# A change to a kernel

A Trainium2 kernel in raw Bass. Each change is traced through the code before it is run; then its result is given, and at the end why.

## The inputs

From the reference program:

~~~python
kernel_name = 'mk_macaron_d1_jaxref_r8_54efab'
_drawn_inputs = setup_inputs
def setup_inputs(seed: int=0):
    np.random.seed(seed)
    _w = jnp.asarray
    def _L0_attn_setup():
        import jax, jax.numpy as jnp
        import numpy as np
        B, S, D, H = (2, 256, 128, 16)
        HD = D // H
        def _rope_cos_sin(seq_len, head_dim, base=10000.0):
            i = jnp.arange(head_dim // 2, dtype=jnp.float32)
            theta = base ** (-2.0 * i / head_dim)
            m = jnp.arange(seq_len, dtype=jnp.float32)
            ang = jnp.outer(m, theta)
            return (jnp.cos(ang), jnp.sin(ang))
        def _apply_rope(x, cos, sin):
            xr = x[..., 0::2]
            xi = x[..., 1::2]
            c = cos[None, :, None, :]
            s = sin[None, :, None, :]
            out_r = xr * c - xi * s
            out_i = xr * s + xi * c
            return jnp.stack([out_r, out_i], axis=-1).reshape(x.shape)
        key = jax.random.key(seed)
        ks = jax.random.split(key, 7)
        sc = 1.0 / np.sqrt(D)
        return {'x': jax.random.normal(ks[0], (B, S, D), dtype=jnp.float32), 'wq_w': jax.random.normal(ks[1], (D, D), dtype=jnp.float32) * sc, 'wq_b': jax.random.normal(ks[2], (D,), dtype=jnp.float32) * 0.01, 'wk_w': jax.random.normal(ks[3], (D, D), dtype=jnp.float32) * sc, 'wk_b': jax.random.normal(ks[4], (D,), dtype=jnp.float32) * 0.01, 'wv_w': jax.random.normal(ks[5], (D, D), dtype=jnp.float32) * sc, 'wv_b': jax.random.normal(ks[6], (D,), dtype=jnp.float32) * 0.01}
    _L0_attn_in = _L0_attn_setup()
    def _L0_ffn_setup():
        import jax, jax.numpy as jnp
        import numpy as np
        key = jax.random.key(seed)
        k1, k2, k3, k4 = jax.random.split(key, 4)
        B, T, M = (4, 256, 128)
        E, F = (16, 512)
        x = jax.random.normal(k1, (B, T, M), dtype=jnp.float32) * 0.02
        Wg = jax.random.normal(k2, (M, E), dtype=jnp.float32) * 0.02
        w1 = jax.random.normal(k3, (E, M, F), dtype=jnp.float32) * 0.02
        w2 = jax.random.normal(k4, (E, F, M), dtype=jnp.float32) * 0.02
        return {'x': x, 'Wg': Wg, 'w1': w1, 'w2': w2}
    _L0_ffn_in = _L0_ffn_setup()
    _d = {'L0_attn_x': _L0_attn_in['x'], 'L0_attn_wq_w': _L0_attn_in['wq_w'], 'L0_attn_wq_b': _L0_attn_in['wq_b'], 'L0_attn_wk_w': _L0_attn_in['wk_w'], 'L0_attn_wk_b': _L0_attn_in['wk_b'], 'L0_attn_wv_w': _L0_attn_in['wv_w'], 'L0_attn_wv_b': _L0_attn_in['wv_b'], 'L0_ffn_Wg': _L0_ffn_in['Wg'], 'L0_ffn_w1': _L0_ffn_in['w1'], 'L0_ffn_w2': _L0_ffn_in['w2']}
    _x0 = _d['L0_attn_x']
    _d['L0_attn_x'] = jax.random.normal(jax.random.fold_in(jax.random.key(seed), 1), (8, 512, 128), dtype=_x0.dtype)
    del _x0
    return _d
def setup_inputs(seed=0):
    import zlib
    import numpy as np
    out = dict(_drawn_inputs(seed))
    spreads = {}
    factors = {'L0_attn_wq_b': 8.0,
     'L0_attn_wk_b': 8.0,
     'L0_attn_wv_b': 5.327,
     'L0_ffn_Wg': 8.0,
     'L0_ffn_w1': 8.0,
     'L0_ffn_w2': 8.0}
    for name, (base, spread) in spreads.items():
        noise = np.random.default_rng([zlib.crc32(name.encode()), seed]).standard_normal(out[name].shape)
        drawn = base * np.exp(spread * noise) if base else spread * noise
        out[name] = jnp.asarray(drawn.astype(out[name].dtype))
    for name, factor in factors.items():
        out[name] = (out[name] * factor).astype(out[name].dtype)
    return out
~~~

## The kernel

This version passes the check below. Parts that the changes do not touch are left out, as marked.

~~~python
from contextlib import ExitStack
import concourse.bass as bass
from concourse import mybir
ALU = mybir.AluOpType
ACT = mybir.ActivationFunctionType
AX = mybir.AxisListType
F32 = mybir.dt.float32
BF16 = mybir.dt.bfloat16
I32 = mybir.dt.int32
U32 = mybir.dt.uint32
P = 128
BATCH, SEQ, D = 8, 512, 128
TOKENS = BATCH * SEQ
TT = SEQ // P
EXPERTS, HID = 16, 512
CAP = TOKENS // EXPERTS
ST = CAP // P
FC = HID // P
ROW = D + 2 + EXPERTS
LOGITS = D + 2
EPS = 1e-5
NOWHERE = 1 << 20
UNROLL = 4
class Steps:
    def __init__(self, eng, sem, start=0):
        self.eng, self.sem, self.start, self.n = eng, sem, start, 0
# ... lines 27 to 31 left out
STAGES = 2
# ... lines 33 to 37 left out
HEADS, HEAD_DIM = 16, 8
QUADS = HEADS // 4
# ... lines 40 to 44 left out
PART_SLOTS = (((0, 2, 1), (3, 5, 2), (4, 4, 1)),
# ... lines 46 to 49 left out
ALL_QUADS = BATCH * QUADS
# ... lines 51 to 58 left out
def macaron_block_kernel(nc, x, wq_t, wk_t, wv_t, qk_bias, v_bias, wg, w1, w2, rope, identity, count_mats,
                         expert_iota, token_number, out):
    SCALE = 1.0 / float(HEAD_DIM) ** 0.5
    with ExitStack() as ctx:
        def sb(name, shape, dt):
            return ctx.enter_context(nc.sbuf_tensor(name, shape, dt))
        def sem(name):
            return ctx.enter_context(nc.semaphore(name))
# ... lines 67 to 76 left out
        w2_sb = sb("w2_sb", [P, EXPERTS, FC, D], F32)
        w1_ring = sb("w1_ring", [P, UNROLL, HID], F32)
        empty = sb("empty", [P, ROW], F32)
        stage = sb("stage", [P, STAGES, TT, ROW], F32)
        xn_t = sb("xn_t", [P, 2, SEQ], F32)
        minus_half = sb("minus_half", [P, TT], F32)
        top = sb("top", [P, TT], F32)
        tied = sb("tied", [P, TT, EXPERTS], F32)
        first = sb("first", [P, TT], F32)
# ... lines 86 to 109 left out
        group_base = sb("group_base", [P, GROUP], F32)
# ... lines 111 to 116 left out
        token_tile = sb("token_tile", [P, ST, EXPERTS], F32)
        token_of = sb("token_of", [P, ST, EXPERTS], I32)
        slot_rows = sb("slot_rows", [P, UNROLL, ST, ROW], F32)
# ... lines 120 to 127 stand in the diff
        slot_exp = sb("slot_exp", [P, 2, ST, EXPERTS], F32)
        slot_sum = sb("slot_sum", [P, ST], F32)
        slot_inverse = sb("slot_inverse", [P, ST], F32)
        slot_weight = sb("slot_weight", [P, ST], F32)
        psum = ctx.enter_context(nc.psum_tensor("psum", [P, 8, 512], F32))
# ... lines 133 to 151 left out
        all_first_ready = sem("all_first_ready")
# ... lines 153 to 161 left out
        row_step = sem("row_step")
# ... lines 163 to 169 left out
        y_row_ready = sem("y_row_ready")
# ... lines 171 to 176 left out
        dispatched = [sem(f"dispatched{s}") for s in range(STAGES)]
# ... lines 178 to 196 left out
        slot_moments_ready = sem("slot_moments_ready")
        slot_rstd_ready = sem("slot_rstd_ready")
# ... lines 199 to 201 left out
        hidden_placed = sem("hidden_placed")
        slot_exp_ready = sem("slot_exp_ready")
        weight_step = sem("weight_step")
        hidden_ready = sem("hidden_ready")
        y_placed = sem("y_placed")
        y_used = sem("y_used")
# ... lines 208 to 213 left out
        x1_rows = sb("x1_rows", [P, 4, TT, D], F32)
# ... lines 215 to 222 left out
        turned = sb("turned", [P, 2, SEQ], F32)
        parts = sb("parts", [P, 2, 3, SEQ], BF16)
        v_flat = sb("v_flat", [P, 3, TT, D], F32)
        v_ring = sb("v_ring", [P, QUADS, TT, 4, 32], F32)
        q_ring = sb("q_ring", [P, QUADS, 2, SEQ], BF16)
        k_ring = sb("k_ring", [P, QUADS, 2, SEQ], BF16)
# ... lines 229 to 237 left out
        attended = sb("attended", [P, TT, D], F32)
# ... lines 239 to 267 left out
        quad_loaded = [sem(f"quad_loaded{g}") for g in range(QUADS)]
# ... lines 269 to 281 left out
        o_turned = sem("o_turned")
        weight_ready = sem("weight_ready")
# ... lines 284 to 289 stand in the diff
            for _ in range(count):
                nc.tensor.matmul(psum[:, bank, 0:2 * P], counters[:, 0, :], counters[:, :, :].rearrange("p a b -> p (a b)"),
                                 start=True, stop=True)
# ... lines 293 to 296 left out
        def centre_gate(dve):
            dve.wait_ge(wg_mean_placed, 1)
            nc.vector.tensor_tensor(wg_centred[:, :], wg_sb[:, :], psum[:, 7, 0:EXPERTS], ALU.subtract
# ... lines 300 to 302 left out
        def measure_group(dve, g):
# ... lines 304 to 312 left out
            nc.vector.tensor_scalar(all_spread[:, group_tiles(g)], all_moments[:, :, 1], EPS, None, ALU.add
                                    ).then_inc(all_moments_ready, 1)
        def invert_group(pool, g):
            pool.wait_ge(all_moments_ready, g + 1)
            nc.gpsimd.tensor_tensor(all_rstd[:, group_tiles(g)], all_spread[:, group_tiles(g)], all_minus_half[:, :],
                                    ALU.pow).then_inc(all_rstd_ready, 1)
# ... lines 319 to 340 left out
        def choose_group(dve, steps, g):
# ... lines 342 to 347 left out
            nc.vector.tensor_tensor(below_of, logits, group_top[:, :].unsqueeze(2).broadcast_to([P, GROUP, EXPERTS]),
                                    ALU.subtract).then_inc(all_below_ready, 1)
            dve.wait_ge(all_below_ready, g + 1)
            steps.did(nc.vector.scalar_tensor_tensor(group_tied[:, :, :], below_of, 0.0,
                                                     iota_low[:, :].unsqueeze(1).broadcast_to([P, GROUP, EXPERTS]),
                                                     ALU.is_ge, ALU.mult))
# ... lines 354 to 358 left out
            nc.vector.tensor_tensor(group_onehot[:, g % 2, :, :],
                                    iota_low[:, :].unsqueeze(1).broadcast_to([P, GROUP, EXPERTS]),
                                    first_of.unsqueeze(2).broadcast_to([P, GROUP, EXPERTS]),
                                    ALU.is_equal).then_inc(all_onehot_ready, 1)
        def count_group(pe, g):
# ... lines 364 to 369 left out
            for t in range(GROUP - 1):
                nc.tensor.matmul(psum[:, bank, first + (t + 1) * EXPERTS:last], counters[:, 1, :],
                                 group_onehot[:, g % 2, t, :].unsqueeze(1).broadcast_to([P, GROUP - 1 - t, EXPERTS]),
# ... lines 373 to 377 left out
        def place_group(dve, steps, g):
# ... lines 379 to 382 left out
            steps.did(nc.vector.tensor_tensor(group_place[:, :, :], earlier,
                                              carry[:, :].unsqueeze(1).broadcast_to([P, GROUP, EXPERTS]), ALU.add))
            steps.settle()
            nc.vector.tensor_tensor(carry[:, :], total, carry[:, :], ALU.add).then_inc(carried, 1)
            steps.did(nc.vector.tensor_tensor(group_place[:, :, :], group_place[:, :, :], group_onehot[:, g % 2, :, :],
                                              ALU.mult))
            steps.settle()
            dve.wait_ge(carried, g + 1)
            nc.vector.tensor_reduce(all_loc[:, group_tiles(g)], group_place[:, :, :], AX.X, ALU.add
# ... lines 392 to 399 left out
        def scale_group(pool, g):
# ... lines 401 to 404 left out
            nc.gpsimd.tensor_tensor(group_scaled[:, :, :], all_below[:, group_tiles(g), :],
                                    all_rstd[:, group_tiles(g)].unsqueeze(2).broadcast_to([P, GROUP, EXPERTS]), ALU.mult
# ... lines 407 to 412 left out
        def weigh_group(dve, g):
            dve.wait_ge(all_exp_ready, g + 1)
            nc.vector.tensor_reduce(group_sum[:, :], group_exp[:, :, :], AX.X, ALU.add).then_inc(sums_read, 1)
# ... lines 416 to 418 left out
            nc.vector.tensor_scalar(weight_of[:, group_tiles(g)], group_sum[:, :], 0.5, None, ALU.mult
                                    ).then_inc(weights_ready, 1)
        def fill_table_rhs(pool, g):
# ... lines 422 to 425 left out
            nc.gpsimd.tensor_tensor(
                table_rhs[:, g % 2, :, :, :],
                group_onehot[:, g % 2, :, :].unsqueeze(2).broadcast_to([P, GROUP, TABLE, EXPERTS]),
                token_parts[:, group_tiles(g), :].unsqueeze(3).broadcast_to([P, GROUP, TABLE, EXPERTS]), ALU.mult
            ).then_inc(rhs_ready, 1)
# ... lines 431 to 436 stand in the diff
            nc.gpsimd.tensor_scalar(group_over[:, :], all_loc[:, tiles], float(CAP), float(2 * NO_ROW),
                                    ALU.is_ge, ALU.mult).then_inc(row_step, 1)
            pool.wait_ge(row_step, 4 * g + 2)
            nc.gpsimd.tensor_tensor(group_base[:, :], group_base[:, :], all_loc[:, tiles], ALU.add).then_inc(row_step, 1)
            pool.wait_ge(row_step, 4 * g + 3)
            nc.gpsimd.tensor_tensor(group_base[:, :], group_base[:, :], group_over[:, :], ALU.add).then_inc(row_step, 1)
            pool.wait_ge(row_step, 4 * g + 4)
            nc.gpsimd.tensor_scalar(y_row_of[:, tiles], group_base[:, :], float(NO_ROW), None, ALU.min
                                    ).then_inc(y_row_ready, 1)
        def add_to_table(pe, g):
            pe.wait_ge(places_marked, g + 1)
            pe.wait_ge(rhs_ready, g + 1)
            for t in range(GROUP):
                for s in range(ST):
# ... lines 451 to 456 left out
        def read_table(dve):
            table = psum[:, 6, 0:ST * TABLE * EXPERTS].rearrange("p (s i e) -> p s i e", s=ST, i=TABLE)
# ... lines 459 to 461 left out
            nc.vector.scalar_tensor_tensor(token_of[:, :, :], token_tile[:, :, :], float(P), table[:, :, 0, :],
                                           ALU.mult, ALU.add).then_inc(table_ready, 1)
# ... lines 464 to 468 left out
        def keep_below(dve, r, s, bank):
            dve.wait_ge(top_ready, r + 1)
            nc.vector.tensor_tensor(stage[:, s, :, LOGITS:], logits_of(bank),
                                    top[:, :].unsqueeze(2).broadcast_to([P, TT, EXPERTS]), ALU.subtract
                                    ).then_inc(below_ready, 1)
        def mark_tied(eng, unit, r, s):
            eng.wait_ge(below_ready, r + 1)
            unit.tensor_scalar(tied[:, :, :], stage[:, s, :, LOGITS:], 0.0, None, ALU.is_ge).then_inc(tied_step, 1)
            eng.wait_ge(tied_step, r + 1)
            unit.tensor_tensor(tied[:, :, :], tied[:, :, :], iota_low[:, :].unsqueeze(1).broadcast_to([P, TT, EXPERTS]),
                               ALU.mult).then_inc(tied_ready, 1)
# ... lines 480 to 482 left out
        def mark_expert(eng, unit, r):
            eng.wait_ge(first_ready, r + 1)
            unit.tensor_tensor(apart[:, :, :], iota_low[:, :].unsqueeze(1).broadcast_to([P, TT, EXPERTS]),
                               first[:, :].unsqueeze(2).broadcast_to([P, TT, EXPERTS]), ALU.subtract
                               ).then_inc(apart_ready, 1)
            eng.wait_ge(apart_ready, r + 1)
            unit.tensor_scalar(onehot[:, :, :], apart[:, :, :], 0.0, None, ALU.is_equal).then_inc(onehot_ready, 1)
            unit.tensor_scalar(base[:, :], first[:, :], float(EXPERTS), float(CAP), ALU.add, ALU.mult
                               ).then_inc(base_ready, 1)
        def take_places(dve, r, bank):
# ... lines 493 to 495 left out
            nc.vector.tensor_tensor(place[:, :, :], earlier,
                                    carry[:, :].unsqueeze(1).broadcast_to([P, TT, EXPERTS]), ALU.add
                                    ).then_inc(placed, 1)
            dve.wait_ge(placed, r + 1)
            nc.vector.tensor_tensor(carry[:, :], psum[:, bank, 128:128 + EXPERTS], carry[:, :], ALU.add
                                    ).then_inc(carry_ready, 1)
        def mask_places(eng, unit, r):
            eng.wait_ge(placed, r + 1)
            unit.tensor_tensor(place[:, :, :], place[:, :, :], onehot[:, :, :], ALU.mult).then_inc(masked, 1)
        def take_loc(dve, r):
            dve.wait_ge(masked, r + 1)
            nc.vector.tensor_reduce(loc[:, :], place[:, :, :], AX.X, ALU.add).then_inc(loc_ready, 1)
        def aim(eng, unit, r, s, b):
            eng.wait_ge(loc_ready, r + 1)
            unit.tensor_scalar(over[:, :], loc[:, :], float(CAP), float(NOWHERE), ALU.is_ge, ALU.mult)
            eng.wait_ge(base_ready, r + 1)
            unit.tensor_tensor(base[:, :], base[:, :], loc[:, :], ALU.add).then_inc(aim_step, 1)
            unit.tensor_scalar(stage[:, s, :, D + 1], loc[:, :], float(CAP), 0.5, ALU.is_lt, ALU.mult)
            unit.tensor_copy(stage[:, s, :, D].bitcast(I32), numbers[:, b * TT:(b + 1) * TT])
            eng.wait_ge(aim_step, 2 * r + 1)
            unit.tensor_tensor(base[:, :], base[:, :], over[:, :], ALU.add).then_inc(aim_step, 1)
            eng.wait_ge(aim_step, 2 * r + 2)
            unit.tensor_scalar(dest[:, s, :], base[:, :], float(2 * NOWHERE), None, ALU.min).then_inc(route_ready, 1)
        def turn_tokens(pe, r, s, bank):
            pe.wait_ge(x2_ready, r + 1)
            for t in range(TT):
                i = nc.tensor.transpose(psum[:, bank, t * P:(t + 1) * P], stage[:, s, t, 0:D], ident[:, :])
# ... lines 523 to 529 left out
        def count_places(pe, r, bank):
# ... lines 531 to 534 left out
            for t in range(TT - 1):
                nc.tensor.matmul(psum[:, bank, 64 + (t + 1) * EXPERTS:64 + TT * EXPERTS], counters[:, 1, :],
                                 onehot[:, t, :].unsqueeze(1).broadcast_to([P, TT - 1 - t, EXPERTS]),
# ... lines 538 to 545 left out
        def scatter_token_tile(pool, r, s, t):
            if t == 0:
                pool.wait_ge(route_ready, r + 1)
            pool.indirect_dma_start(
                out=slots[:, :],
                out_offset=bass.IndirectOffsetOnAxis(ap=dest[:, s, t:t + 1].bitcast(U32), axis=0),
                in_=stage[:, s, t, :], in_offset=None, bounds_check=TOKENS - 1,
                oob_is_err=False).then_inc(dispatched[s], 16)
# ... lines 554 to 561 left out
        def gather_slots(pool, n):
            k = n % UNROLL
            if n >= UNROLL:
                pool.wait_ge(slot_xn_ready, n - UNROLL + 1)
            for s in range(ST):
                pool.indirect_dma_start(
                    out=slot_rows[:, k, s, 0:D], out_offset=None, in_=x[:, :],
                    in_offset=bass.IndirectOffsetOnAxis(ap=token_of[:, s, n:n + 1].bitcast(U32), axis=0),
                    bounds_check=TOKENS - 1, oob_is_err=False).then_inc(slots_gathered[k], 16)
        def load_slots(sp, n):
            e, k = n % EXPERTS, n % UNROLL
            sp.wait_ge(y_used, n - UNROLL + 1)
            sp.dma_start(slot_rows[:, k, :, :], slots[e * CAP:(e + 1) * CAP, :].rearrange("(s p) c -> p s c", p=P)
                         ).then_inc(slots_loaded[k], 16)
        def wait_slots(dve, n):
            k, turn = n % UNROLL, n % EXPERTS // UNROLL
            if n < EXPERTS:
                dve.wait_ge(slots_gathered[k], 16 * ST * (turn + 1))
            else:
                dve.wait_ge(slots_loaded[k], 16 * (turn + 1))
        def wait_rows(dve, n):
            k, turn = n % UNROLL, n % EXPERTS // UNROLL
            if n >= EXPERTS and turn > 0:
                dve.wait_ge(rows_written[k], 16 * ST * turn)
            elif n >= UNROLL:
                dve.wait_ge(y_written[k], 16 * (turn if n < EXPERTS else EXPERTS // UNROLL))
        def measure_slots(dve, n):
            k = n % UNROLL
            wait_slots(dve, n)
            for s in range(ST):
                i = nc.vector.bn_stats(slot_stats[:, s, :], slot_rows[:, k, s, 0:D])
            i.then_inc(slot_stats_ready, 1)
            dve.wait_ge(slot_stats_ready, 2 * n + 1)
            for s in range(ST):
# ... lines 596 to 643 stand in the diff
            for s in range(ST):
                i = nc.vector.scalar_tensor_tensor(new_rows[:, k, s, 0:D], psum[:, 6 + k % 2, s * D:(s + 1) * D],
                                                   slot_weight[:, s:s + 1], slot_rows[:, k, s, 0:D],
                                                   ALU.mult, ALU.add)
            i.then_inc(y_used, 1)
        def turn_slots(pe, n, k):
            pe.wait_ge(slot_xn_ready, n + 1)
# ... lines 651 to 657 stand in the diff
            for c in range(FC):
                i = nc.tensor.matmul(psum[:, 2 + 2 * (k % 2) + c // 2, (c % 2) * CAP:(c % 2 + 1) * CAP],
                                     w1_ring[:, k, c * P:(c + 1) * P], slot_xn_t[:, k % 2, :],
# ... lines 661 to 666 stand in the diff
                pe.wait_ge(w2_loaded[n // UNROLL], 16)
            pe.wait_ge(hidden_ready, 2 * n + 2)
            if n >= 2:
# ... lines 670 to 676 stand in the diff
                    if s == 0 and c == 0:
                        i.then_inc(w1_used, 1)
            i.then_inc(y_placed, 1)
# ... lines 680 to 691 stand in the diff
            for s in range(ST):
                pool.indirect_dma_start(
                    out=out[:, :],
                    out_offset=bass.IndirectOffsetOnAxis(ap=new_rows[:, k, s, D:D + 1].bitcast(U32), axis=0),
                    in_=new_rows[:, k, s, 0:D], in_offset=None, bounds_check=TOKENS - 1,
                    oob_is_err=False).then_inc(rows_written[k], 16)
        def write_y(sp, n):
            k = n % UNROLL
            sp.wait_ge(y_used, n + 1)
            sp.dma_start(y_rows[n * CAP:(n + 1) * CAP, :].rearrange("(s p) c -> p s c", p=P), new_rows[:, k, :, 0:D]
                         ).then_inc(y_written[k], 16)
# ... lines 703 to 712 stand in the diff
                if n + UNROLL < EXPERTS:
                    gather_slots(pool, n + UNROLL)
                if n in (1, 3, 5, 7):
# ... lines 716 to 724 left out
                if n + 3 < last:
                    invert_slot_deviation(pool, n + 3, (n + 3) % UNROLL)
                scatter_rows(pool, n)
# ... lines 728 to 735 stand in the diff
                expert_out(pe, n, n + 2 < last)
# ... lines 737 to 747 stand in the diff
                if n + 2 < last:
                    keep_slots_turned(act, n + 2, (n + 2) % UNROLL)
                if layer == 1 and n + 2 < last:
# ... lines 751 to 755 left out
                    act.dma_start(y_rows[TOKENS:TOKENS + 1, :], empty[0:1, 0:D]).then_inc(no_row_written, 16)
                    clear_slots(act)
        def dve_experts(dve, layer):
# ... lines 759 to 771 stand in the diff
                        measure_group(dve, (n + 1) // 2)
                    if n in (6, 8, 10, 12):
# ... lines 774 to 793 left out
        def batch_bench(b):
            uses = {}
            for g in range(QUADS):
                if b * QUADS + g + 1 < ALL_QUADS:
                    uses[g * UNITS + SHIFT_AT] = ("shift", b * QUADS + g + 1)
# ... lines 799 to 809 left out
        def bench_order():
            order = [(("turn", 1), 0)] + [(("project", 1, c), (c + 1) % 2) for c in range(4)] + [(("v", 1), 1)]
            order.append((("shift", 0), 0))
            for b in range(BATCH):
                uses = batch_bench(b)
                for g in range(QUADS):
                    q = b * QUADS + g
# ... lines 817 to 825 left out
        def bench_done(what):
# ... lines 827 to 831 left out
            if kind == "sums":
                return (sums_ready, n + 1) if n < ALL_PAIRS - 1 else (attended_ready, ALL_QUADS)
# ... lines 834 to 849 left out
        def load_x1(sp, n):
            if n >= 4:
                sp.wait_ge(x2_ready, n - 3)
            sp.dma_start(x1_rows[:, n % 4, :, :], x[n * SEQ:(n + 1) * SEQ, :].rearrange("(t p) d -> p t d", p=P)
# ... lines 854 to 866 left out
        def gather_first_y(pool):
            pool.wait_ge(no_row_written, 16)
            pool.wait_ge(y_row_ready, GROUPS)
# ... lines 870 to 879 left out
        def add_first_y(dve, n):
            wait_y(dve, n)
            for t in range(TT):
                i = nc.vector.scalar_tensor_tensor(x1_rows[:, n % 4, t, :], prep_y[:, n % 2, t, :],
                                                   weight_of[:, n * TT + t:n * TT + t + 1], x1_rows[:, n % 4, t, :],
                                                   ALU.mult, ALU.add)
            i.then_inc(x1_ready, 1)
        def add_half(dve, h):
# ... lines 888 to 891 left out
            for t in (2 * h, 2 * h + 1):
                i = nc.vector.scalar_tensor_tensor(x1_rows[:, 0, t, :], prep_y[:, 0, t, :], weight_of[:, t:t + 1],
                                                   x1_rows[:, 0, t, :], ALU.mult, ALU.add)
            return i
        def measure_half(dve, steps, h):
# ... lines 897 to 905 left out
            nc.vector.tensor_scalar(prep_spread[:, 2 * h:2 * h + 2], prep_moments[:, 2 * h:2 * h + 2, 1], EPS, None,
                                    ALU.add).then_inc(half_moments_ready, 1)
        def invert_half(pool, h):
            pool.wait_ge(half_moments_ready, h + 1)
            nc.gpsimd.tensor_tensor(prep_rstd[:, 2 * h:2 * h + 2], prep_spread[:, 2 * h:2 * h + 2],
                                    minus_half[:, 0:2], ALU.pow).then_inc(half_rstd_ready, 1)
# ... lines 912 to 929 left out
        def rotate_placed(dve, c, side):
            at = 2 * c + side
            dve.wait_ge(prep_placed, 2 + at)
            nc.vector.scalar_tensor_tensor(proj[:, at, :], psum[:, BENCH["project", 0, at], :], bias_sb[:, at:at + 1],
                                           rope_sb[:, side, :], ALU.add, ALU.mult).then_inc(sides_rotated, 1)
# ... lines 935 to 1010 left out
        def keep_v(act, n):
            act.wait_ge(prep_placed, (n + 1) * PREPARED)
            if n >= 3:
                act.wait_ge(v_filled, (n - 2) * QUADS)
# ... lines 1015 to 1028 left out
        def keep_first_part(eng, copy, n, c):
# ... lines 1030 to 1032 left out
            copy(parts[:, c, 0, :], turned[:, c, :]).then_inc(first_part_ready, 1)
# ... lines 1034 to 1037 left out
        def keep_second_part(eng, copy, n, c):
            eng.wait_ge(rest_ready, n * 2 + (c + 1))
            copy(parts[:, c, 1, :], turned[:, c, :]).then_inc(second_part_ready, 1)
# ... lines 1041 to 1049 left out
        def write_part(eng, n, c, part):
            eng.wait_ge((first_part_ready, second_part_ready, parts_ready)[part], n * 2 + (c + 1))
            first, last, step = PART_SLOTS[c][part]
# ... lines 1053 to 1059 left out
        def load_side(eng, q, c):
            n, g = divmod(q, QUADS)
            eng.wait_ge(parts_written[c], (n + 1) * 16 * PARTS)
            if q >= QUADS:
                eng.wait_ge(scores_placed, (q - QUADS + 1) * UNITS)
# ... lines 1065 to 1073 left out
        def fill_v(pool, q):
            n, g = divmod(q, QUADS)
            pool.wait_ge(prep_kept, kept_before(n + 1))
            if q >= QUADS:
                pool.wait_ge(o_placed, q - QUADS + 1)
            nc.gpsimd.tensor_tensor(
# ... lines 1080 to 1082 left out
                .broadcast_to([P, TT, 4, HEAD_DIM]), ALU.add).then_inc(v_filled, 1)
# ... lines 1084 to 1102 left out
        def split_shift(pool, q):
# ... lines 1104 to 1109 left out
            nc.gpsimd.tensor_tensor(shift_rest[:, :, :], largest, parts_of[:, :, 0, :], ALU.subtract
# ... lines 1111 to 1114 left out
            nc.gpsimd.tensor_tensor(parts_of[:, :, 2, :], shift_rest[:, :, :], parts_of[:, :, 1, :], ALU.subtract
# ... lines 1116 to 1127 left out
        def load_shift_side(eng, q, par):
            eng.wait_ge(shift_kept, q + 1)
            first = 64 * par + ROWS
            eng.dma_start(q_ring[first:first + SHIFTS, q % QUADS, :, :],
# ... lines 1132 to 1135 left out
        def score_pair(pe, q, j):
            g = q % QUADS
# ... lines 1138 to 1147 left out
        def exponential(act, q, j):
# ... lines 1149 to 1151 left out
            nc.scalar.activation(probs[:, tile, 2 * pair:2 * pair + 2, :], psum[:, bank:bank + 2, :], ACT.Exp, scale=SCALE
                                 ).then_inc(scores_used, 1)
        def weigh(pe, q, tile, half):
# ... lines 1155 to 1162 left out
            for head in range(4):
                i = nc.tensor.matmul(psum[32 * head:32 * head + 32, BENCH["weighed", pair], columns],
                                     v_ring[:, q % QUADS, tile, head, :], probs[:, tile, head, columns],
# ... lines 1166 to 1181 left out
        def attended_of(q):
            g = q % QUADS
            return attended[:, :, 32 * g:32 * g + 32].rearrange("p t (h d) -> p t h d", h=4)
        def keep_turned_sums(act, pair):
            act.wait_ge(o_turned, pair + 1)
            if pair >= 2:
                act.wait_ge(attended_ready, 2 * (pair - 1))
# ... lines 1189 to 1193 left out
        def divide(pool, pair):
            pool.wait_ge(weight_ready, pair + 1)
            if pair % 2 == 0 and pair > 0:
                pool.wait_ge(x2_ready, pair // 2)
            for odd in range(2):
                first = odd * (HEAD_DIM + 1)
                nc.gpsimd.tensor_tensor(
                    attended_of(2 * pair + odd),
                    sums_kept[:, pair % 2, :, first:first + HEAD_DIM].rearrange("p (t h) d -> p t h d", t=TT),
                    weight[:, pair % 2, :, odd].rearrange("p (t h) -> p t h", t=TT).unsqueeze(3)
                    .broadcast_to([P, TT, 4, HEAD_DIM]), ALU.mult).then_inc(attended_ready, 1)
        def divide_last(dve, pair):
# ... lines 1206 to 1209 left out
            dve.wait_ge(attended_ready, 2 * pair)
            for odd in range(2):
                first = odd * (HEAD_DIM + 1)
                nc.vector.tensor_tensor(
                    attended_of(2 * pair + odd),
# ... lines 1215 to 1229 stand in the diff
                         ).then_inc(x2_passed, 16)
        def pe_batch(pe, b):
            uses = batch_bench(b)
            for g in range(QUADS):
                q = b * QUADS + g
# ... lines 1235 to 1263 left out
        def act_batch(act, b):
            uses = batch_bench(b)
            for g in range(QUADS):
                q = b * QUADS + g
# ... lines 1268 to 1285 left out
        def dve_batch(dve, b):
            r = b - 1
            for g in range(QUADS):
                q = b * QUADS + g
# ... lines 1290 to 1315 left out
        def pool_batch(pool, b):
            q, r = b * QUADS, b - 1
# ... lines 1318 to 1324 left out
            if b > 0:
                fill_v(pool, q + 3)
                divide(pool, 2 * b - 1)
                add_residual(pool, nc.gpsimd, r)
# ... lines 1329 to 1365 left out
            if b + 1 < BATCH:
                split_shift(pool, q + 4)
# ... lines 1368 to 1373 stand in the diff
                rotate_by(pool, nc.gpsimd, b + 2, 1, 0)
                rotate_by(pool, nc.gpsimd, b + 2, 1, 1)
# ... lines 1376 to 1385 left out
        def sp_batch(sp, b):
            for g in range(QUADS):
                q = b * QUADS + g
# ... lines 1389 to 1407 left out
        attention_constants = [(wq_sb[:, :, :], wq_t), (wk_sb[:, :, :], wk_t), (wv_sb[:, :], wv_t),
                               (bias_sb[:, :], qk_bias), (v_bias_sb[:, :], v_bias.broadcast_to([P, D])),
# ... lines 1410 to 1420 left out
        def clear_slots(eng):
            eng.dma_start(slots.rearrange("(n p) c -> p n c", p=P),
                          empty[:, :].unsqueeze(1).broadcast_to([P, TOKENS // P, ROW])
                          ).then_inc(slots_cleared, 16)
        @block.sync
        def _(sp):
# ... lines 1427 to 1449 left out
            for s in range(STAGES):
                sp.wait_ge(dispatched[s], 16 * TT * (BATCH // STAGES))
# ... lines 1452 to 1456 left out
            for k in range(UNROLL):
                sp.wait_ge(rows_written[k], 16 * ST * (EXPERTS // UNROLL))
        @block.gpsimd
        def _(pool):
            nc.gpsimd.memset(all_minus_half[:, :], -0.5).then_inc(empty_ready, 1)
            nc.gpsimd.memset(minus_half[:, :], -0.5).then_inc(empty_ready, 1)
# ... lines 1463 to 1486 left out
            for q in range(QUADS):
# ... lines 1488 to 1503 left out
        def _(dve):
# ... lines 1505 to 1552 left out
            prep_normalize(dve, nc.vector, 1)
            for q in range(2):
                for j in range(UNITS):
# ... lines 1556 to 1562 stand in the diff
            mark_tied(dve, nc.vector, LAST_ROUTED, s)
            take_first(dve, LAST_ROUTED)
            mark_expert(dve, nc.vector, LAST_ROUTED)
# ... lines 1566 to 1598 left out
        def _(pe):
# ... lines 1600 to 1612 left out
            group_logits(pe, 3)
            count_group(pe, 2)
            add_to_table(pe, 1)
# ... lines 1616 to 1621 stand in the diff
            turn_half(pe, 0).then_inc(half_placed, 1)
            turn_half(pe, 1).then_inc(prep_placed, 1)
# ... lines 1624 to 1626 left out
            keep_array_busy(pe, 115, 0)
# ... lines 1628 to 1631 left out
            for q in range(2):
                for j in range(UNITS):
# ... lines 1634 to 1640 left out
                        pe.wait_ge(prep_kept, kept_before(2))
                    if q == 1 and j > 0:
                        keep_array_busy(pe, 4, 1)
# ... lines 1644 to 1657 stand in the diff
    import ml_dtypes
    import numpy as np
    import concourse.bacc as bacc
    from concourse.bass_utils import run_bass_kernel_spmd
    quad, par, feat, pair = np.meshgrid(np.arange(QUADS), np.arange(2), np.arange(HEAD_DIM), np.arange(2),
# ... lines 1663 to 1698 left out
~~~

## The check

Each version is built for the chip and then run in the instruction-level simulator with its race detector on. The run must end, and the outputs must be finite and agree with the reference within bounds. A version can fail by a data race, a semaphore race, a deadlock, NaN or inf, wrong values, a read of memory that it has not written, or a refusal by the build. The simulator fills memory that was never written with NaN and refuses most reads of bytes that still belong to an earlier tile.

## Change 1, to the kernel above

~~~diff
--- before.py
+++ after.py
@@ -120,8 +120,8 @@
         new_rows = sb("new_rows", [P, UNROLL, ST, ROW], F32)
         slot_stats = sb("slot_stats", [P, ST, 6], F32)
         slot_moments = sb("slot_moments", [P, 2, ST, 2], F32)
-        slot_spread = sb("slot_spread", [P, 2, ST], F32)
-        slot_rstd = sb("slot_rstd", [P, 2, ST], F32)
+        slot_spread = sb("slot_spread", [P, UNROLL, ST], F32)
+        slot_rstd = sb("slot_rstd", [P, UNROLL, ST], F32)
         slot_xn = sb("slot_xn", [P, 2, ST, D], F32)
         slot_xn_t = sb("slot_xn_t", [P, 2, CAP], F32)
         hidden = sb("hidden", [P, 2, FC, CAP], F32)
@@ -284,6 +284,7 @@
         sums_ready = sem("sums_ready")
         attended_ready = sem("attended_ready")
         x2_ready = sem("x2_ready")
+        early_residual = sem("early_residual")
         x2_passed = sem("x2_passed")
         block = ctx.enter_context(nc.Block())
         def keep_array_busy(pe, count, bank):
@@ -431,6 +432,8 @@
         def find_y_rows(pool, g):
             tiles = group_tiles(g)
             pool.wait_ge(all_first_ready, g + 1)
+            if g > 0:
+                pool.wait_ge(y_row_ready, g)
             nc.gpsimd.tensor_scalar(group_base[:, :], all_first[:, tiles], float(EXPERTS), float(CAP), ALU.add, ALU.mult
                                     ).then_inc(row_step, 1)
             pool.wait_ge(all_loc_ready, g + 1)
@@ -596,48 +599,53 @@
                 i = nc.vector.bn_aggr(slot_moments[:, k % 2, s, :], slot_stats[:, s, :])
             i.then_inc(slot_stats_ready, 1)
             dve.wait_ge(slot_stats_ready, 2 * n + 2)
-            nc.vector.tensor_scalar(slot_spread[:, k % 2, :], slot_moments[:, k % 2, :, 1], EPS, None, ALU.add
-                                    ).then_inc(slot_moments_ready, 1)
         def invert_slot_deviation(pool, n, k):
             pool.wait_ge(slot_moments_ready, n + 1)
-            if n >= EXPERTS + 2:
-                pool.wait_ge(slot_exp_ready, n - EXPERTS - 1)
-            nc.gpsimd.tensor_tensor(slot_rstd[:, k % 2, :], slot_spread[:, k % 2, :], minus_half[:, 0:ST], ALU.pow
+            if n >= UNROLL:
+                pool.wait_ge(y_used, n - UNROLL + 1)
+            nc.gpsimd.tensor_tensor(slot_rstd[:, k, :], slot_spread[:, k, :], minus_half[:, 0:ST], ALU.pow
                                     ).then_inc(slot_rstd_ready, 1)
-        def normalize_slots(dve, n, k):
-            dve.wait_ge(slot_rstd_ready, n + 1)
+        def centre_slots(dve, n, k):
             for s in range(ST):
                 i = nc.vector.tensor_scalar(slot_xn[:, k % 2, s, :], slot_rows[:, k, s, 0:D],
-                                            slot_moments[:, k % 2, s, 0:1], slot_rstd[:, k % 2, s:s + 1],
-                                            ALU.subtract, ALU.mult)
+                                            slot_moments[:, k % 2, s, 0:1], None, ALU.subtract)
             i.then_inc(slot_xn_ready, 1)
+            nc.vector.tensor_scalar(slot_spread[:, k, :], slot_moments[:, k % 2, :, 1], EPS, None, ALU.add
+                                    ).then_inc(slot_moments_ready, 1)
         def keep_expert(dve, n):
             k = n % UNROLL
+            dve.wait_ge(slot_rstd_ready, n + 1)
             dve.wait_ge(y_placed, n + 1)
             wait_rows(dve, n)
-            nc.vector.tensor_copy(new_rows[:, k, :, 0:D],
-                                  psum[:, 6 + k % 2, 0:ST * D].rearrange("p (s d) -> p s d", s=ST)).then_inc(y_used, 1)
+            nc.vector.tensor_tensor(new_rows[:, k, :, 0:D],
+                                    psum[:, 6 + k % 2, 0:ST * D].rearrange("p (s d) -> p s d", s=ST),
+                                    slot_rstd[:, k, :].unsqueeze(2).broadcast_to([P, ST, D]), ALU.mult
+                                    ).then_inc(y_used, 1)
         def slot_exponentials(act, n):
             k = n % UNROLL
             act.wait_ge(slot_rstd_ready, n + 1)
             if n >= EXPERTS + 2:
-                act.wait_ge(weight_step, 3 * (n - EXPERTS - 2) + 1)
+                act.wait_ge(weight_step, 4 * (n - EXPERTS - 2) + 1)
             for s in range(ST):
                 i = nc.scalar.activation(slot_exp[:, k % 2, s, :], slot_rows[:, k, s, LOGITS:], ACT.Exp,
-                                         scale=slot_rstd[:, k % 2, s:s + 1])
+                                         scale=slot_rstd[:, k, s:s + 1])
             i.then_inc(slot_exp_ready, 1)
         def weigh_slots(dve, n):
-            k, step = n % UNROLL, 3 * (n - EXPERTS)
+            k, step = n % UNROLL, 4 * (n - EXPERTS)
             dve.wait_ge(slot_exp_ready, n - EXPERTS + 1)
             nc.vector.tensor_reduce(slot_sum[:, :], slot_exp[:, k % 2, :, :], AX.X, ALU.add).then_inc(weight_step, 1)
             dve.wait_ge(weight_step, step + 1)
             nc.vector.reciprocal(slot_inverse[:, :], slot_sum[:, :]).then_inc(weight_step, 1)
             dve.wait_ge(weight_step, step + 2)
-            nc.vector.tensor_tensor(slot_weight[:, :], slot_inverse[:, :], slot_rows[:, k, :, D + 1], ALU.mult
+            nc.vector.tensor_tensor(slot_inverse[:, :], slot_inverse[:, :], slot_rows[:, k, :, D + 1], ALU.mult
+                                    ).then_inc(weight_step, 1)
+            dve.wait_ge(weight_step, step + 3)
+            dve.wait_ge(slot_rstd_ready, n + 1)
+            nc.vector.tensor_tensor(slot_weight[:, :], slot_inverse[:, :], slot_rstd[:, k, :], ALU.mult
                                     ).then_inc(weight_step, 1)
         def add_expert(dve, n):
             k = n % UNROLL
-            dve.wait_ge(weight_step, 3 * (n - EXPERTS) + 3)
+            dve.wait_ge(weight_step, 4 * (n - EXPERTS) + 4)
             dve.wait_ge(y_placed, n + 1)
             wait_rows(dve, n)
             nc.vector.tensor_copy(new_rows[:, k, :, D].bitcast(I32), slot_rows[:, k, :, D].bitcast(I32))
@@ -651,7 +659,7 @@
             for s in range(ST):
                 i = nc.tensor.transpose(psum[:, k % 2, s * P:(s + 1) * P], slot_xn[:, k % 2, s, :], ident[:, :])
             i.then_inc(slot_xn_t_placed, 1)
-        def expert_in(pe, n):
+        def expert_in(pe, n, turned=None):
             k = n % UNROLL
             pe.wait_ge(slot_xn_t_ready, n + 1)
             pe.wait_ge(w1_loaded[k], (n // UNROLL + 1) * 16)
@@ -661,6 +669,8 @@
                                      start=True, stop=True)
                 if c % 2 == 1:
                     i.then_inc(hidden_placed, 1)
+                if c == 1 and turned is not None:
+                    turn_slots(pe, turned, turned % UNROLL)
         def expert_out(pe, n, turn_next):
             e, k = n % EXPERTS, n % UNROLL
             if n < EXPERTS and n % UNROLL == 0:
@@ -670,7 +680,7 @@
                 pe.wait_ge(y_used, n - 1)
             for s in range(ST):
                 for c in range(FC):
-                    if turn_next and (s, c) == (ST - 1, FC - 2):
+                    if turn_next and (s, c) == (ST - 1, 0):
                         turn_slots(pe, n + 2, (k + 2) % UNROLL)
                     i = nc.tensor.matmul(psum[:, 6 + k % 2, s * D:(s + 1) * D], hidden[:, k % 2, c, s * P:(s + 1) * P],
                                          w2_sb[:, e, c, :], start=c == 0, stop=c == FC - 1)
@@ -680,12 +690,14 @@
         def keep_slots_turned(act, n, k):
             act.wait_ge(slot_xn_t_placed, n + 1)
             nc.scalar.copy(slot_xn_t[:, k % 2, :], psum[:, k % 2, 0:CAP]).then_inc(slot_xn_t_ready, 1)
+        def rectify_part(act, n, k, c):
+            act.wait_ge(hidden_placed, 2 * n + c // 2 + 1)
+            nc.scalar.activation(hidden[:, k % 2, c:c + 2, :],
+                                 psum[:, 2 + 2 * (k % 2) + c // 2, :].rearrange("p (c n) -> p c n", c=2),
+                                 ACT.Relu).then_inc(hidden_ready, 1)
         def rectify(act, n, k):
             for c in range(0, FC, 2):
-                act.wait_ge(hidden_placed, 2 * n + c // 2 + 1)
-                nc.scalar.activation(hidden[:, k % 2, c:c + 2, :],
-                                     psum[:, 2 + 2 * (k % 2) + c // 2, :].rearrange("p (c n) -> p c n", c=2),
-                                     ACT.Relu).then_inc(hidden_ready, 1)
+                rectify_part(act, n, k, c)
         def scatter_rows(pool, n):
             k = n % UNROLL
             pool.wait_ge(y_used, n + 1)
@@ -703,10 +715,10 @@
         def pool_first_experts(pool):
             gather_slots(pool, 0)
             gather_slots(pool, 1)
+            gather_slots(pool, 2)
+            gather_slots(pool, 3)
             invert_slot_deviation(pool, 0, 0)
-            gather_slots(pool, 2)
             invert_slot_deviation(pool, 1, 1)
-            gather_slots(pool, 3)
             for n in range(EXPERTS):
                 if n + 2 < EXPERTS:
                     invert_slot_deviation(pool, n + 2, (n + 2) % UNROLL)
@@ -728,8 +740,7 @@
         def pe_experts(pe, layer):
             first, last = layer * EXPERTS, (layer + 1) * EXPERTS
             turn_slots(pe, first, 0)
-            turn_slots(pe, first + 1, 1)
-            expert_in(pe, first)
+            expert_in(pe, first, first + 1)
             for n in range(first, last):
                 if n + 1 < last:
                     expert_in(pe, n + 1)
@@ -737,11 +748,12 @@
         def act_experts(act, layer):
             first, last = layer * EXPERTS, (layer + 1) * EXPERTS
             keep_slots_turned(act, first, 0)
+            rectify_part(act, first, 0, 0)
             keep_slots_turned(act, first + 1, 1)
+            rectify_part(act, first, 0, 2)
             if layer == 1:
                 slot_exponentials(act, first)
                 slot_exponentials(act, first + 1)
-            rectify(act, first, 0)
             for n in range(first, last):
                 if n + 1 < last:
                     rectify(act, n + 1, (n + 1) % UNROLL)
@@ -759,13 +771,12 @@
             first, last = layer * EXPERTS, (layer + 1) * EXPERTS
             for n in range(first, first + 2):
                 measure_slots(dve, n)
-            for n in range(first, first + 2):
-                normalize_slots(dve, n, n % UNROLL)
+                centre_slots(dve, n, n % UNROLL)
             for n in range(first, last):
                 if n + 2 < last:
                     measure_slots(dve, n + 2)
                     dve.wait_ge(slot_xn_t_placed, n + 1)
-                    normalize_slots(dve, n + 2, (n + 2) % UNROLL)
+                    centre_slots(dve, n + 2, (n + 2) % UNROLL)
                 if layer == 0:
                     keep_expert(dve, n)
                     if n in (1, 3, 5):
@@ -1215,15 +1226,25 @@
                     turned_sums(pair)[:, :, first:first + HEAD_DIM].rearrange("p (t h) d -> p t h d", t=TT),
                     weight[:, pair % 2, :, odd].rearrange("p (t h) -> p t h", t=TT).unsqueeze(3)
                     .broadcast_to([P, TT, 4, HEAD_DIM]), ALU.mult).then_inc(attended_ready, 1)
-        def add_residual(eng, unit, b):
-            s = b % 2
-            eng.wait_ge(attended_ready, (b + 1) * QUADS)
+        def wait_residual(eng, b, quads):
+            eng.wait_ge(attended_ready, b * QUADS + quads)
             if b >= 2:
-                eng.wait_ge(dispatched[s], 16 * TT * (b // 2))
+                eng.wait_ge(dispatched[b % 2], 16 * TT * (b // 2))
             if b > 0:
                 eng.wait_ge(x2_passed, b * 16)
-            unit.tensor_tensor(stage[:, s, :, 0:D], x1_rows[:, b % 4, :, :], attended[:, :, :], ALU.add
+        def add_residual(eng, unit, b):
+            wait_residual(eng, b, QUADS)
+            unit.tensor_tensor(stage[:, b % 2, :, 0:D], x1_rows[:, b % 4, :, :], attended[:, :, :], ALU.add
                                ).then_inc(x2_ready, 1)
+        def add_early_residual(pool, b):
+            wait_residual(pool, b, 2)
+            nc.gpsimd.tensor_tensor(stage[:, b % 2, :, 0:D // 2], x1_rows[:, b % 4, :, 0:D // 2],
+                                    attended[:, :, 0:D // 2], ALU.add).then_inc(early_residual, 1)
+        def add_late_residual(dve, b):
+            wait_residual(dve, b, QUADS)
+            dve.wait_ge(early_residual, 1)
+            nc.vector.tensor_tensor(stage[:, b % 2, :, D // 2:D], x1_rows[:, b % 4, :, D // 2:],
+                                    attended[:, :, D // 2:], ALU.add).then_inc(x2_ready, 1)
         def pass_x2(sp, b):
             sp.wait_ge(x2_ready, b + 1)
             sp.dma_start(out[b * SEQ:(b + 1) * SEQ, :].rearrange("(t p) d -> p t d", p=P), stage[:, b % 2, :, 0:D]
@@ -1368,6 +1389,8 @@
             if b > 0:
                 aim(pool, nc.gpsimd, r, r % 2, r)
             divide(pool, 2 * b)
+            if b == BATCH - 1:
+                add_early_residual(pool, b)
             if b + 1 < BATCH:
                 fill_v(pool, q + 6)
             if b + 2 < BATCH:
@@ -1556,7 +1579,7 @@
                     take_max(dve, q, j)
             attend_all(dve, dve_batch)
             divide_last(dve, ALL_PAIRS - 1)
-            add_residual(dve, nc.vector, BATCH - 1)
+            add_late_residual(dve, BATCH - 1)
             s = (BATCH - 1) % 2
             take_top(dve, LAST_ROUTED, BENCH["logits", BATCH - 1])
             keep_below(dve, LAST_ROUTED, s, BENCH["logits", BATCH - 1])
@@ -1616,6 +1639,7 @@
             count_group(pe, 3)
             add_to_table(pe, 2)
             add_to_table(pe, 3)
+            keep_array_busy(pe, 48, 0)
             pe_experts(pe, 0)
             keep_array_busy(pe, 112, 0)
             pe.wait_ge(weights_loaded, 16 * len(attention_constants))
@@ -1644,14 +1668,18 @@
             attend_all(pe, pe_batch)
             for half in range(2):
                 weigh(pe, LAST_QUAD, TT - 1, half)
+            keep_array_busy(pe, 4, 2)
             turn_sums(pe, ALL_PAIRS - 1)
             s = (BATCH - 1) % 2
+            keep_array_busy(pe, 14, 2)
             wait_bench(pe, ("tokens", BATCH - 1))
             turn_tokens(pe, LAST_ROUTED, s, BENCH["tokens", BATCH - 1])
+            keep_array_busy(pe, 4, 2)
             gate_logits(pe, LAST_ROUTED, s, BENCH["logits", BATCH - 1])
+            keep_array_busy(pe, 16, 2)
             wait_bench(pe, ("counts", BATCH - 1))
             count_places(pe, LAST_ROUTED, BENCH["counts", BATCH - 1])
-            keep_array_busy(pe, 90, 2)
+            keep_array_busy(pe, 110, 2)
             pe_experts(pe, 1)
 def kernel(L0_attn_x, L0_attn_wq_w, L0_attn_wq_b, L0_attn_wk_w, L0_attn_wk_b, L0_attn_wv_w, L0_attn_wv_b,
            L0_ffn_Wg, L0_ffn_w1, L0_ffn_w2):
~~~

### Trace

1. Hunks in order.
- `slot_spread`, `slot_rstd` grow from 2 slots to UNROLL = 4.
- New semaphore `early_residual`.
- `find_y_rows` gains a Pool wait on `y_row_ready`.
- Expert slots: the spread write moves from `measure_slots` to the new `centre_slots`. `slot_xn` is only centred. `keep_expert` multiplies by `slot_rstd`. `invert_slot_deviation` waits on `y_used`. `weigh_slots` takes 4 `weight_step` instead of 3.
- `expert_in` may turn another expert's slots midway; `expert_out` turns earlier, at (1,0).
- `rectify` is split into parts.
- Pool gathers 0..3 come before the inverts.
- `pe_experts`, `act_experts`, `dve_experts` prologues are reordered.
- The last residual is split: Pool columns 0:64, DVE 64:128.
- `keep_array_busy` is added into banks 0 and 2.

2. Arithmetic. Is moving rstd past the ReLU valid? rstd = (var + EPS)^-0.5 is positive, so relu(rstd·h) = rstd·relu(h), and both matmuls are linear. Layer 0: `keep_expert` multiplies `psum` by `slot_rstd[:, k, :]` broadcast to [P,2,128]. Layer 1: `slot_weight` = inverse · row[D+1] · rstd, applied once by `add_expert`. The exponentials still use `scale=slot_rstd[:, k, s:s + 1]`. Values agree up to fp32 rounding.

3. Operand legality. `keep_expert` has one PSUM tensor and one SBUF tensor on DVE; the Trainium skill's PSUM page allows at most one PSUM tensor input. `centre_slots` has a [P,1] pointer scalar and no second op. The Pool residual and pow touch only SBUF. The ring slices are [P,2], matching `minus_half[:, 0:ST]`.

4. DVE read-after-write in `centre_slots`: is `slot_moments` visible? `measure_slots(n)` ends with `dve.wait_ge(slot_stats_ready, 2 * n + 2)`, and `centre_slots` comes after it in both prologue and loop. The spread reads `slot_moments[:, k % 2, :, 1]` before the next same-parity `bn_aggr`, which is later on DVE's strict FIFO. Closed.

5. `slot_spread` reuse. At iteration n DVE writes expert n+2, over the slot of n-2. Its Pool reader is counted by `slot_rstd_ready` n-1. DVE has already passed `keep_expert(n-1)` with `wait_ge(slot_rstd_ready, n)`; in layer 1, `weigh_slots(n-1)` waits for the same value. For 16 and 17 `keep_expert(15)` waited for 16. Closed.

6. `slot_rstd` reuse. Pool writing n=4 waits `y_used` 1, so `keep_expert(0)` has read slot 0; n=16 waits 13, expert 12. For n=20 it waits 17: `add_expert(16)` comes after `weight_step` 4, after both the DVE read and `slot_exp_ready` for ACT's read. The removed `slot_exp_ready` wait is therefore covered transitively.

7. Does the new `y_used` wait deadlock Pool? Layer 0, trip n: `invert(n+2)` needs `y_used` n-1 (from experts through n-2) and `slot_moments_ready` n+3 from `centre_slots(n+2)`. That centre precedes `keep_expert(n)` on DVE and needs `slot_xn_t_placed` n+1, already issued by PE. Gather n+2 was issued at trip n-2 or in the prologue. Layer 1: `invert(n+3)` needs `y_used` n and centre(n+3), which DVE makes after `add_expert(n)`; that add needs scatter n-4 (from n=20) and inverts up to n, all earlier in Pool order, and y n from PE. The last, `invert(31)` at n=28, needs 28. No cycle in the printed lines; the layer 1 Pool prologue is left out.

8. `weight_step` count: expert 16 makes 1..4, expert 17 makes 5..8. ACT at n=18 waits 1, which is expert 16's reduce, the reader of `slot_exp[0]`. `add_expert(16)` waits 4 and expert 31's waits 64. The in-place multiply waits step+2 and the final product step+3. Consistent.

9. `slot_xn` and `slot_rows`. `slot_xn_ready` still follows the centring of both s. A layer 0 gather of n+4 waits n+1, after which only `bn_stats` and the centring have read those rows. The later spread position does not touch rows. `slot_xn[n%2]` rewrite waits `slot_xn_t_placed` n+1. For 16 and 17 `keep_expert(15)` had waited `y_placed` 16, after all layer 0 turns on PE.

10. PE/ACT prologue. PE: turn 0, matmuls c=0,1 into bank 2, turn 1 into bank 1, matmuls c=2,3 into bank 3. ACT: copy 0, `rectify_part` c=0 waits `hidden_placed` 1, copy 1, part c=2 waits 2. The orders match. ACT reads bank 2 while PE is in banks 1 and 3, so no bank is shared. With first=16 the values are 33 and 34; `hidden[0]` was last read by `expert_out(14)`, earlier on PE, whose matmuls complete in order.

11. Turn at (s,c)=(1,0). The s=0 group is complete and s=1 has not started, so the transpose into bank n%2 splits no group, and y is in bank 6 or 7. That bank's earlier ACT reader was awaited by `slot_xn_t_ready` in `expert_in(n)`. `turn_slots(n+2)` waits for centre(n+2), which precedes `keep_expert(n)` on DVE, so there is no cycle with `y_placed`. The reuse of `slot_xn_t[n%2]` follows `expert_in(n)` on PE.

12. `find_y_rows`: group g waits `y_row_ready` g, raised by g-1's final min on the same queue. It gives order to the `group_base` rewrite and cannot block.

13. Early residual, b=7. `wait_residual(pool, 7, 2)`: `attended_ready` 30 is pairs 0..14 at two each, and `divide(14)` just before writes quads 28, 29, columns 0:64. `divide_last` waits 30 before raising to 32, so only Pool's own increments can make 30. `dispatched[1]` 192 means rounds 1, 3, 5; `x2_passed` 112 means batches 0..6, and `pass_x2(6)` depends on `x2_ready` 7 from Pool's `add_residual(6)` earlier in this batch. The scatter calls and SP's batch order are left out.

14. Is the row data ready? `x1_rows[:, 3]` for batch 7 is upstream of the v and scores whose results `divide(14)` consumed via `weight_ready` 15. `stage[1]`'s former readers are closed by `dispatched` and `x2_passed`.

15. Late half: DVE waits 32 and `early_residual` 1, writes 64:128, raises `x2_ready` to 8. PE and SP then see both halves. `divide_last` writes columns 64:128 only, disjoint from Pool's read.

16. Added busy matmuls. Bank 0 after `add_to_table(pe, 3)`: `places_marked` 4 follows DVE's work on all groups; the table is in bank 6. Exact group banks are left out. Bank 2: after the last `weigh`, its probs need the last exponential. The passing code already wrote bank 2 right after `count_places` while counts were unread, so counts are not there; the banks of tokens, logits and turned sums are left out. No printed line puts a live value in bank 2.

17. Weighing: growth is 32 bytes per partition in all plus one semaphore. The riskiest new access is Pool's write of the 4-deep `slot_rstd` against DVE and ACT readers, closed by `pool.wait_ge(y_used, n - UNROLL + 1)`; next is the bank 2 filler, resting on unseen maps. No printed line gives a failure, so the forecast is that the change passes.

Verdict before the run: it passes the check (chance of passing: 84 in 100).

### Result

The version passed the check. It also gave the right result on a Trainium2 chip.

## Why change 1 passed

A near version failed with a data race:

~~~text
RaceCondition: Single-core race (core 0)
WRITE(group_base) without proper synchronization with prior op READ(group_base) which is Pool instruction #39, but this WRITE is only synchronized with Pool instructions through #38.
Prior Instruction I-773 :  PL TensorScalarPtr wait:S[row_step]>=4 out=[dt.int32@y_row_of_set:[[32, 128], [1, 8]]] in=[dt.float32@group_base_set:[[8, 128], [1, 8]], 4096] op0=AluOpType.min reverse0=False op1=AluOpType.bypass reverse1=False apply_transpose=False is_tensor_scalar_addr=False is_scalar_tensor_tensor=False is_tensor_tensor_scan=False negate_second_output=False  update:S[y_row_ready]++1
[cut]
~~~

From that version to this one:

~~~diff
--- before.py
+++ after.py
@@ -433,4 +433,6 @@
             tiles = group_tiles(g)
             pool.wait_ge(all_first_ready, g + 1)
+            if g > 0:
+                pool.wait_ge(y_row_ready, g)
             nc.gpsimd.tensor_scalar(group_base[:, :], all_first[:, tiles], float(EXPERTS), float(CAP), ALU.add, ALU.mult
                                     ).then_inc(row_step, 1)
~~~

The place that could most easily break is `group_base`, one [P, GROUP] buffer that Pool rewrites for every group. In `find_y_rows` the last instruction of group g-1, the `ALU.min` into `y_row_of`, reads `group_base` and raises `y_row_ready`. The first instruction of group g overwrites `group_base`. The waits on `row_step` cover only the four earlier steps of a group, and the final read raises another semaphore.

The added `pool.wait_ge(y_row_ready, g)` closes this: y_row_ready reaches g only when the min of group g-1 has completed.

Without these two lines the near version fails on exactly that pair. The message names the prior read as I-773, a `min` from `group_base` to `y_row_of` that waits `row_step>=4`, so it is group 0's, and says the write is synchronized only through Pool instruction #38 while the read is #39. The rule comes from the message: program order on Pool does not by itself order a write after an earlier read.

The kernel before the change passes without these two lines, so the rest of the change opened the race. The likely reason is the move from `normalize_slots` to `centre_slots`. The old helper waited for `slot_rstd_ready`, so Pool's later waits on `slot_moments_ready` and `slot_xn_ready` implied that earlier Pool instructions had completed; `centre_slots` has no such wait. The `find_y_rows` calls are among the left-out lines, so this is inferred.

The expert part holds as well: `pool.wait_ge(y_used, n - UNROLL + 1)` puts the `slot_rstd` rewrite after its DVE reader and, in layer 1, through `weight_step`, after ACT's exponentials.

The trace in hindsight. The forecast was right. Step 12 met the deciding line and read it correctly as ordering the `group_base` rewrite after the min of group g-1, but treated it as minor; step 17 ranked `slot_rstd` and bank 2 as the riskiest places and left it out. No step asked why the line is needed now, when the kernel before the change passes without it.

Step 4 reaches a true conclusion by a false reason: "DVE's strict FIFO" does not close a write after an earlier read, by the same rule. What orders the next same-parity `bn_aggr` is its wait on `slot_stats_ready`, raised by a `bn_stats` that is queued on DVE after the spread.

Step 11's "That bank's earlier ACT reader was awaited by `slot_xn_t_ready` in `expert_in(n)`" holds: bank n%2 was last copied for expert n. Step 8's counts hold: expert 31 ends at 64. Step 13's 30, 192 and 112 hold.

Steps 7, 13 and 16 rested partly on left-out lines: the layer 1 Pool prologue, the scatter calls, and the bank maps for turned sums, tokens and logits. The pass settles those doubts for the simulator, and the chip run gave the right result.

To carry over. When a Pool helper reuses one scratch buffer on each call, check that the first write of the next call waits, directly or through another engine, for the last reader of the previous call to complete, not only for the steps between. A change that removes a wait on another engine can remove such an indirect path.
